# A change to a kernel

A Trainium2 kernel in raw Bass. Each change is traced through the code before it is run; then its result is given, and at the end why.

## The inputs

From the reference program:

~~~python
kernel_name = 'mk_recurrent_d2_jaxref_r8_9a9610'
~~~

The reference program's inputs, by name, type and shape:

~~~text
L0_attn_x: float32 [8, 512, 128]
L0_attn_W_dq: float32 [64, 128]
L0_attn_W_uq: float32 [128, 64]
L0_attn_W_dkv: float32 [64, 128]
L0_attn_W_uk: float32 [128, 64]
L0_attn_W_uv: float32 [128, 64]
L0_attn_W_o: float32 [128, 128]
L0_ffn_w1: float32 [8, 128, 64]
L0_ffn_b1: float32 [8, 64]
L0_ffn_w2: float32 [8, 64, 128]
L0_ffn_b2: float32 [8, 128]
L0_ffn_centroids: float32 [8, 128]
L0_ffn_w_route: float32 [8, 128]
L1_attn_Wk: float32 [64, 128]
L1_attn_bk: float32 [64]
L1_attn_Wv: float32 [128, 128]
L1_attn_bv: float32 [128]
L1_attn_Wq: float32 [64, 128]
L1_attn_bq: float32 [64]
L1_attn_gamma: float32 [128]
L1_attn_beta: float32 [128]
L1_ffn_weight: float32 [128, 128]
~~~

## The kernel

This version passes the check below. Parts that the changes do not touch are left out, as marked.

~~~python
from contextlib import ExitStack
import concourse.bass as bass
from concourse import mybir
ALU = mybir.AluOpType
ACT = mybir.ActivationFunctionType
F32 = mybir.dt.float32
BF16 = mybir.dt.bfloat16
AX_X = mybir.AxisListType.X
P = 128
HEADS, HD = 16, 8
EXPERTS, HID = 8, 64
DS = 64
VK = 128 + DS
LR = 0.01
LN_EPS = 1e-5
NORM_EPS = 1e-12
# ... lines 17 to 26 stand in the diff
UNITS = 10
ONES = 1 + 0x3F80 / 2 ** 23
LEVELS = 7
SQ = 32
IN_SQUARE = 4
A_PIECES = ("xnt", "q", "k", "logits", "gt", "m_rows0", "h0", "h1", "h2", "h3", "v", "gb0", "gb1", "gb2", "gb3", "m_rows1", "out")
C0_PIECES = ("c_xn2t", "c_kt", "c_vk", "c_gram", "lev_a1", "lev_a2", "lev_a3", "lev_a4", "lev_a5", "lev_a6",
# ... lines 34 to 71 left out
PLAN_SECOND = ("load_x", "ln1_stats", "ln1_rstd", "ln1_norm", "xnt", "q", "k", "stacks0", "stacks1")
PLAN_NEXT = ("rn", "logits", "gates", "gate_norm", "gt", "h0", "h1", "h2", "h3", "gelu", "v", "m_parts0", "m_rows0", "m_parts1")
# ... lines 74 to 76 left out
class SecondLayer:
    TILES3, TILES2 = 10, 5
    def __init__(self, tiles3, tiles2, vk, squares, small, banks):
# ... lines 80 to 83 left out
        self.diag, self.inv_sq, self.invT_sq, self.a_sq = (squares4[:, n, :].rearrange("p (i c) -> p i c", c=SQ) for n in range(4))
# ... lines 85 to 88 left out
        self.rhs, self.u_sb, self.state = squares
        self.stats, self.mv, self.vare, self.rstd = small
        self.ps_c0, self.ps_c1 = banks
class Seq:
    def __init__(self, c):
        self.c, self.parity = c, c % 2
    def count(self, per, k):
        return self.c * per + k
def head_of(grp, hh):
    return FH * (grp // FILLS) + FILLS * hh + grp % FILLS
def iteration(second, nxt, cur, prev, older, plan=PLAN):
    for step in range(1 + max(at[0] for at in plan)):
        for u in range(UNITS):
            if step < GROUPS:
                yield "unit", (cur, nxt, step, u)
            for name in plan.get((step, u), []):
                if name.startswith("fill"):
                    yield "fill", (int(name.removeprefix("fill")),)
# ... lines 107 to 110 left out
                of = second if name in PLAN_SECOND else nxt if name in PLAN_NEXT else \
                    cur if name in PLAN_CURRENT or name.startswith("last:") else older if name in PLAN_OLDER else prev
                name = name.removeprefix("last:").removeprefix("prev:")
                if of is not None:
                    yield name, (of, step) if name in ("pv0", "pv1") else (of, step - 1) if name in ("pv2", "yt") else (of,)
# ... lines 116 to 125 left out
def numbers(pieces, last_apart=False):
    table, count = {}, [0, 0]
    for piece, at in schedule():
        if piece in pieces:
            own = int(last_apart and at[0].c == SEQUENCES - 1)
            table[at[0].c, piece] = count[own]
# ... lines 132 to 138 left out
def two_layers(nc, x_in, W_dq, W_uq, W_dkv, W_uk, W_uv, W_o, w1_in, b1_in, w2_in, b2_in, cent_in, route_in,
               Wk_in, bk_in, Wv_in, bv_in, Wq_in, bq_in, gamma_in, beta_in, sign_in, out):
    SEQS, TOK, D = x_in.shape
    NT = TOK // P
    QL = W_dq.shape[0]
    KVL = W_dkv.shape[0]
    NC = EXPERTS * HID // P
    assert D == P and NT == 4 and SEQS == SEQUENCES and NC == 4
    with ExitStack() as ctx:
        def sb(name, shape, dt=F32):
            return ctx.enter_context(nc.sbuf_tensor(name, shape, dt))
# ... lines 150 to 153 left out
        ps_s = psum("ps_s", [P, 2, 512])
        ps_e = psum("ps_e", [P, 2, 512])
# ... lines 156 to 160 left out
        identb = sb("identb", [P, P], BF16)
        negmask = sb("negmask", [P, P], BF16)
        eye_sq = sb("eye_sq", [P, SQ])
        low_sq = sb("low_sq", [P, SQ])
        up_sq = sb("up_sq", [P, IN_SQUARE, SQ])
        strict = sb("strict", [P, P])
        pick = sb("pick", [MAXROW, NC, P], BF16)
# ... lines 168 to 173 stand in the diff
        uqT = sb("uqT", [QL, P])
        oT = sb("oT", [P, P])
        wqeT = sb("wqeT", [P, P])
        keffT = sb("keffT", [KVL, P])
        veff = sb("veff", [KVL, P])
        w_q = sb("w_q", [P, P])
        w_k = sb("w_k", [P, P])
# ... lines 181 to 192 left out
        b2p = sb("b2p", [MAXROW, PARTS, P], BF16)
# ... lines 194 to 204 left out
        qst = [sb(f"qst{p}", [P, HEADS, TOK], BF16) for p in range(2)]
        kst = [sb(f"kst{p}", [P, HEADS, TOK], BF16) for p in range(2)]
        vaug = sb("vaug", [P, NT, HEADS, 32])
# ... lines 208 to 212 left out
        xnT = [sb(f"xnT{p}", [P, TOK]) for p in range(2)]
# ... lines 214 to 216 left out
        parts = [sb(n, [P, PARTS, TOK], BF16) for n in ("qparts", "kparts")]
        rest = [xn[:, :, :].rearrange("p i d -> p (i d)"), sb("krest", [P, TOK])[:, :]]
# ... lines 219 to 229 left out
        gparts = sb("gparts", [P, NT, PARTS, QUAD], BF16)
        gT = sb("gT", [MAXROW, TOK], BF16)
        hid = sb("hid", [P, NC, TOK])
        tG = sb("tG", [P, TOK])
        cand = sb("cand", [P, NT, HEADS, 3])
        nm = sb("nm", [P, NT, HALF_HEADS])
        nmrest = sb("nmrest", [P, NT, HALF_HEADS])
# ... lines 237 to 242 stand in the diff
        def tile3(t):
            return t.rearrange("p (i d) -> p i d", i=NT)
        small = (stats, mv, vare, rstd)
        body = SecondLayer([tile3(sb(f"second{n}", [P, TOK])[:, :]) for n in range(SecondLayer.TILES3)],
                           [sb(f"second_flat{n}", [P, TOK])[:, :] for n in range(SecondLayer.TILES2)],
                           sb("vk", [P, NT, VK])[:, :, :], [sb(n, [P, P])[:, :] for n in ("rhs", "u_sb", "state")], small,
                           (ps_c0[:, :], ps_c1[:, :]))
        done = [t[:, 2 * n:2 * n + 2, :].bitcast(F32) for t in (qst[0], kst[0]) for n in range(HEADS // 2)]
        small = [[None, sb(f"last_{n}", shape)] for n, shape in (
            ("stats", [P, NT, 6]), ("mv", [P, NT, 2]), ("vare", [P, 2, NT]), ("rstd", [P, 2, NT]))]
        last = SecondLayer([t.rearrange("p a (x d) -> p (a x) d", d=P) for t in done[:SecondLayer.TILES3]],
                           [t.rearrange("p a c -> p (a c)") for t in done[SecondLayer.TILES3:SecondLayer.TILES3 + SecondLayer.TILES2]],
                           parts[0][:, :, :].rearrange("p r q -> p (r q)").bitcast(F32).rearrange("p (i d) -> p i d", i=NT),
                           [rest[1][:, P * n:P * n + P] for n in range(3)], small, (ps_s[:, 0, :], ps_s[:, 1, :]))
# ... lines 257 to 263 stand in the diff
        s_filled s_emptied e_filled e_emptied
        stats0 stats1 mv0 mv1 var0 var1 rstd0 rstd1 norm0 norm1 norm2
        ss_ready ssm_ready rn_ready hi_ready mid_ready parts_ready
        cos_ready top_ready keep_ready dlt_ready ex_ready gm_ready gsum_ready grec_ready gate_ready
        ghi_ready grest_ready gmid_ready gparts_ready gelu_ready tg_ready
        nm_ready mhi_ready mrest_ready mmid_ready mparts_ready
        rden_ready attg_ready x1_ready y3_filled early_ready sy_ready
        diag_ready dtmp_ready inv1_ready invt_ready pair_ready blocks_ready turned_ready tf_ready syg_ready out_ready""".split()
        S = {n: sem(n) for n in names}
        second_names = """c0_filled c0_emptied c1_filled c1_emptied stats1 mv1 var1 rstd1 norm1 norm2
        diag_ready dtmp_ready inv1_ready invt_ready pair_ready blocks_ready turned_ready tf_ready syg_ready out_ready stored""".split()
        body.S = S
        last.S = {n: sem("last_" + n) for n in second_names}
        def second_layer(b):
            return (last, Seq(0)) if b.c == SEQS - 1 else (body, b)
# ... lines 279 to 283 left out
        def half_bank(bank, lv, a):
            return bank[:, :].rearrange("p (i n a w) -> p i n a w", i=NT, a=2, w=1 << lv)[:, :, :, a, :]
        def bcast(ap, axis, n):
            ap = ap.unsqueeze(axis)
            shape = list(ap.shape)
            shape[axis] = n
            return ap.to_broadcast(shape)
        def run(pieces):
            for name, at in schedule():
                if name in pieces:
                    pieces[name](*at)
# ... lines 295 to 300 left out
        loads = [
            (w2s[:, :, :], w2_in.rearrange("(c a) f d -> (a f) c d", a=2))] + [
            (b2f[QUAD * r:QUAD * r + PARTS * EXPERTS, :], bcast(b2_in, 0, PARTS)) for r in range(PARTS)] + [
            (vkrow[:, 0:P], row(bv_in)), (vkrow[:, P:P + DS], row(bk_in))]
        late_loads = [
            (nat["o"][:, :], W_o), (nat["uv"][:, :], W_uv), (nat["wk"][:, :], Wk_in), (nat["wq"][:, :], Wq_in), (nat["wv"][:, :], Wv_in),
            (nat["sg"][:, :], sign_in)]
        zero_loads = [
            (vecs[0:NC, :], b1_in.rearrange("(c a) f -> c (a f)", a=2)), (vecs[NC:NC + 1, :], row(gamma_in)),
            (vecs[NC + 1:NC + 2, :], row(beta_in)), (vecs[NC + 2:NC + 3, DS:P], row(bk_in)), (vecs[NC + 3:NC + 4, DS:P], row(bq_in))]
        Q_LOADED, K_LOADED, LATE_LOADED = 16 * len(q_loads), 16 * len(k_loads), 16 * len(late_loads)
# ... lines 312 to 317 stand in the diff
            for dst, src in k_loads:
# ... lines 319 to 324 stand in the diff
            def dram(view, b):
                return view[b.c]
            def load_residual(b):
                after(sp, S["x1_ready"], b.count(1, 0))
                sp.dma_start(x_res[:, :, :], dram(x_view, b)).then_inc(S["res_loaded"], 16)
            def load_x(b):
                sp.wait_ge(S["parts_ready"], b.count(2, -1))
                sp.dma_start(xn[:, :, :], dram(x_view, b)).then_inc(S["x_loaded"], 16)
            def write_parts(b, n):
                after(sp, S[f"stack_loaded1_{b.parity}"], 16 * STACK_DMAS * (b.c // 2))
# ... lines 335 to 337 left out
                for r, ready in enumerate(("hi_ready", "mid_ready", "parts_ready")):
                    for t in tensors:
                        sp.wait_ge(S[ready], b.count(2, t + 1))
                        to = (q_scratch[b.parity][:, r], k_scratch[b.parity][r])[t]
                        sp.dma_start(to.rearrange("d h q -> h d q"), parts[t][:, r, :]).then_inc(S["scratch_written"], 16)
            def load_stacks(b, half):
                heads = slice(HALF_HEADS * half, HALF_HEADS * (half + 1))
                span = slice(HALF_HEADS * TOK * half, HALF_HEADS * TOK * (half + 1))
# ... lines 346 to 357 stand in the diff
            def m_rows(b, half):
                sp.wait_ge(S["a_emptied"], A_NUMBER[b.c, f"m_rows{half}"] + 1)
                after(sp, S["mrow_loaded"], b.count(32, 16 * half))
                sp.dma_start(max_scratch, mrow[:, :]).then_inc(S["mscratch_written"], 16)
                sp.wait_ge(S["mscratch_written"], b.count(32, 16 * half + 16))
                sp.dma_start(qst[b.parity][PAIRS:SROWS, HALF_HEADS * half:HALF_HEADS * (half + 1), :].rearrange("r h q -> r (h q)"),
                             max_scratch.rearrange("(r h) q -> r h q", r=PARTS)[:, 0:HALF_HEADS, :].rearrange("r h q -> r (h q)"),
                             max_dma_last_dim=4096).then_inc(S["mrow_loaded"], 16)
# ... lines 366 to 371 stand in the diff
            def c_out(b):
                r, o = second_layer(b)
                if b.c == SEQS - 1:
                    return store_last(b, slice(NT - 1, NT), 2)
                sp.wait_ge(r.S["out_ready"], o.count(1, 1))
                sp.dma_start(dram(out_view, b), r.out_sb[:, :, :]).then_inc(r.S["stored"], 16)
            def store_last(b, tiles, n):
                sp.wait_ge(last.S["out_ready"], n)
                sp.dma_start(dram(out_view, b)[:, tiles, :], last.out_sb[:, tiles, :]).then_inc(last.S["stored"], 16)
            run({"gb0": load_residual, "load_x": load_x, "q": lambda b: write_parts(b, 0), "k": lambda b: write_parts(b, 1),
# ... lines 382 to 384 left out
            sp.wait_ge(body.S["stored"], 16 * (SEQS - 1))
            sp.wait_ge(last.S["stored"], 32)
        @block.gpsimd
        def _(pool):
            g = nc.gpsimd
            steps = [0]
            def chain(ins):
                steps[0] += 1
                ins.then_inc(S["mask_step"], 1)
                pool.wait_ge(S["mask_step"], steps[0])
            chain(g.memset(ident[:, :], 0.0))
            chain(g.affine_select(out=ident[:, :], in_=ident[:, :], compare_op=ALU.not_equal, fill=1.0, base=0,
                                  pattern=[[-1, P]], channel_multiplier=1))
            g.tensor_copy(identb[:, :], ident[:, :]).then_inc(S["const_ready"], 1)
            chain(g.memset(vecs[:, :], 0.0))
# ... lines 400 to 412 stand in the diff
                chain(g.memset(cand[:, :, :, :], -3e38))
                chain(g.memset(mparts[:, :, :, :], 0.0))
                chain(g.memset(gparts[:, :, :, :], 0.0))
                g.memset(gT[:, :], 0.0).then_inc(S["const_ready"], 1)
            def centroids():
                pool.wait_ge(S["cent_ss_ready"], 1)
                chain(g.tensor_scalar(cent_rn[:, 0:1], cent_ss[:, :], NORM_EPS * NORM_EPS, None, ALU.max))
                g.tensor_tensor(cent_rn[:, 1:2], cent_rn[:, 0:1], halfpow[0:EXPERTS, 0, 0:1], ALU.pow).then_inc(S["cent_rn_ready"], 1)
            def masks():
                chain(g.memset(vaug[:, :, :, :], 0.0))
                for odd in range(FILLS):
                    chain(g.memset(vaug[:, :, odd:HEADS:FILLS, FW * odd + HD:FW * odd + HD + 1], 1.0))
                chain(g.memset(pick[:, :, :], 0.0))
                for r in range(PARTS):
                    chain(g.affine_select(out=pick[:, :, :].rearrange("p c (a f) -> p c a f", a=2),
                                          in_=pick[:, :, :].rearrange("p c (a f) -> p c a f", a=2),
                                          compare_op=ALU.not_equal, fill=1.0, base=-EXPERTS * r,
                                          pattern=[[-2, NC], [-1, 2], [0, HID]], channel_multiplier=1))
                pool.sem_inc(S["masks_ready"], 1)
            def masks2():
                chain(g.memset(strict[:, :], 1.0))
                chain(g.affine_select(out=strict[:, :], in_=strict[:, :], compare_op=ALU.is_gt, fill=0.0, base=0,
                                      pattern=[[1, P]], channel_multiplier=-1))
                full = body.hn
                low = full[:, 0, :].rearrange("p (n a) -> p n a", a=2)[:, :, 0]
                chain(g.memset(full[:, :, :], 0.0))
                chain(g.memset(low, 1.0))
                chain(g.affine_select(out=low, in_=low, compare_op=ALU.is_equal, fill=0.0, base=-1,
                                      pattern=[[-2, P // 2]], channel_multiplier=1))
                for n in range(P // SQ):
                    sq = slice(SQ * n, SQ * n + SQ)
                    chain(g.tensor_copy(low_sq[sq, :], full[sq, 0, sq]))
                    chain(g.tensor_copy(eye_sq[sq, :], ident[sq, sq]))
                chain(g.memset(full[:, :, :], 0.0))
                for lv in range(1, IN_SQUARE + 1):
# ... lines 448 to 450 left out
                    chain(g.memset(second, 1.0))
                    chain(g.affine_select(out=second, in_=second, compare_op=ALU.is_ge, fill=0.0, base=0,
                                          pattern=[[-2 * w, nb], [0, w]], channel_multiplier=1))
                    chain(g.affine_select(out=second, in_=second, compare_op=ALU.is_ge, fill=0.0, base=w - 1,
                                          pattern=[[2 * w, nb], [0, w]], channel_multiplier=-1))
                for n in range(P // SQ):
                    sq = slice(SQ * n, SQ * n + SQ)
                    chain(g.tensor_copy(up_sq[sq, :, :], full[sq, :, sq]))
                chain(g.memset(body.invT, 0.0))
                chain(g.memset(body.inv_lo, 0.0))
                pool.sem_inc(S["masks_ready"], 1)
            def ln_rstd(n, b):
                r, o = second_layer(b) if n else (body, b)
# ... lines 464 to 491 left out
            def gates(b):
                pool.wait_ge(S["gate_ready"], b.count(1, 1))
                def rows(n):
                    return gparts[:, :, :, EXPERTS * n:EXPERTS * (n + 1)]
                g.tensor_copy(rows(0), bcast(gate[:, :, :], 2, PARTS)).then_inc(S["ghi_ready"], 1)
# ... lines 497 to 499 left out
                g.tensor_copy(rows(1), bcast(grest[:, :, :], 2, PARTS)).then_inc(S["gmid_ready"], 1)
                pool.wait_ge(S["gmid_ready"], b.count(1, 1))
                g.tensor_tensor(rows(2), bcast(grest[:, :, :], 2, PARTS), rows(1), ALU.subtract).then_inc(S["gparts_ready"], 1)
            def m_parts(b, half):
                H = HALF_HEADS
# ... lines 505 to 516 left out
            def x1_piece(b):
                p = b.parity
# ... lines 519 to 526 left out
            def c_gram(b):
                r, o = second_layer(b)
                pool.wait_ge(r.S["diag_ready"], o.count(P // SQ, P // SQ))
                g.tensor_tensor(r.a_sq, r.diag, bcast(low_sq[:, :], 1, NT), ALU.mult).then_inc(r.S["dtmp_ready"], 1)
                pool.wait_ge(r.S["dtmp_ready"], o.count(1, 1))
                g.tensor_tensor(r.inv_sq, bcast(eye_sq[:, :], 1, NT), r.a_sq, ALU.subtract).then_inc(r.S["inv1_ready"], 1)
                g.tensor_tensor(r.pair_up[:, 0, :, :], r.diag, bcast(up_sq[:, 0, :], 1, NT), ALU.mult).then_inc(r.S["pair_ready"], 1)
                more = IN_SQUARE - 1
                g.tensor_tensor(r.pair_up[:, 1:, :, :], bcast(r.diag, 1, more), bcast(up_sq[:, 1:, :], 2, NT), ALU.mult)\
                    .then_inc(r.S["pair_ready"], 1)
            def c_out(b):
# ... lines 538 to 547 left out
                g.tensor_tensor(r.out_sb[:, :, :], x1[b.parity][:, :, :], r.syg[:, :, :], ALU.add).then_inc(r.S["out_ready"], 1)
            def c_ffn(b):
# ... lines 550 to 556 left out
                g.tensor_tensor(last.out_sb[:, :, :], x1[b.parity][:, :, :], last.syg[:, :, :], ALU.add).then_inc(S["early_ready"], 1)
            def zero_state(b):
                pool.wait_ge(S["e_filled"], b.count(GROUPS * UNITS, 0))
                g.memset(last.state, 0.0)
# ... lines 561 to 568 left out
        def _(pe):
            mm, tr = nc.tensor.matmul, nc.tensor.transpose
            pe.wait_ge(S["const_ready"], 1)
            done = [0]
            def prep(ins):
                done[0] += 1
                ins.then_inc(S["prep_pe"], 1)
            def ready(n):
                pe.wait_ge(S["prep_out"], n)
            def before_maxima():
                pe.wait_ge(S["const_ready"], 4)
                keep_busy(8)
            def keep_busy(n):
                for _ in range(n):
                    mm(ps_e[:, 1, :].rearrange("p (a c) -> p a c", c=P), identb[:, :], bcast(identb[:, :], 1, 4), start=True, stop=True,
                       skip_group_check=True)
            def weights():
                keep_busy(7)
                pe.wait_ge(S["q_loaded"], Q_LOADED)
                prep(tr(ps_s[0:QL, 0, 0:P], nat["uq"][:, :], ident[:, :]))
                keep_busy(1)
                ready(1)
                prep(mm(ps_s[:, 1, 0:P], uqT[:, :], nat["dq"][:, :], start=True, stop=True))
                prep(mm(ps_e[:, 0, 0:P], nat["dq"][:, :], uqT[:, :], start=True, stop=True))
# ... lines 593 to 595 left out
                prep(mm(ps_c0[0:KVL, 0:P], nat["uk"][:, :], wqeT[:, :], start=True, stop=True))
                keep_busy(3)
            def weight_k():
                ready(4)
                prep(mm(ps_c1[:, 0:P], nat["dkv"][:, :], keffT[:, :], start=True, stop=True))
            def prepare():
                pe.wait_ge(S["loaded"], LOADED)
# ... lines 603 to 606 left out
                pe.wait_ge(S["expert_loaded"], 16)
            def prepare2():
# ... lines 609 to 613 left out
                prep(tr(ps_v[:, 0:P], nat["wv"][:, :], ident[:, :]))
                prep(mm(ps_e[:, 0, 0:VK], ones_row[:, :], vkrow[:, :], start=True, stop=True))
            def prepare3():
                ready(14)
                prep(mm(ps_c0[0:KVL, 0:P], nat["uv"][:, :], oT[:, :], start=True, stop=True))
            def prepare4():
                ready(17)
                prep(mm(ps_c1[:, 0:P], nat["dkv"][:, :], veff[:, :], start=True, stop=True))
            def settle():
                pe.wait_ge(S["masks_ready"], 2)
                pe.wait_ge(S["ones_loaded"], 32)
                ready(PREP_OUT)
            def a_fill(b, n):
                after(pe, S["a_emptied"], A_NUMBER[b.c, n])
            def c0_fill(b, n):
                r, o = second_layer(b)
                after(pe, r.S["c0_emptied"], C0_NUMBER[b.c, n])
            def c1_fill(b, n):
                r, o = second_layer(b)
                after(pe, r.S["c1_emptied"], C1_NUMBER[b.c, n])
            def tok(i):
                return slice(i * P, (i + 1) * P)
            def xnt(b):
                a_fill(b, "xnt")
                pe.wait_ge(S["norm0"], b.count(NT, NT))
                for i in range(NT):
                    last = tr(ps_a[:, tok(i)], x_tile(b)[:, i, :], ident[:, :])
# ... lines 641 to 643 left out
            def qk(b, n):
                bank = ps_a
                if b.c == 0 and n == 1:
                    bank = ps_v
# ... lines 648 to 650 left out
                mm(bank[:, :], (w_q, w_k)[n][:, :], xnT[b.parity][:, :], start=True, stop=True).then_inc(S["a_filled"], 1)
                if b.c == 0 and n == 1:
                    keep_busy(3)
            def v(b):
# ... lines 655 to 657 left out
                for i in range(NT):
                    last = mm(ps_a[:, tok(i)], xnT[b.parity][:, tok(i)], w_v[:, :], start=True, stop=True)
                last.then_inc(S["a_filled"], 1)
            def logits(b):
# ... lines 662 to 664 left out
                for i in range(NT):
                    last = mm(ps_a[:, 16 * i:16 * i + 16], xnT[b.parity][:, tok(i)], rwT[:, :], start=True, stop=True)
                last.then_inc(S["a_filled"], 1)
            def gt(b):
                a_fill(b, "gt")
                pe.wait_ge(S["gparts_ready"], b.count(1, 1))
                for i in range(NT):
                    last = tr(ps_a[:, :].bitcast(BF16)[0:MAXROW, tok(i)],
                              gparts[:, i, :, :].rearrange("p r e -> p (r e)"), identb[:, :])
                last.then_inc(S["a_filled"], 1)
            def h(b, c):
                a_fill(b, f"h{c}")
                mm(ps_a[:, :], w1s[:, 2 * c:2 * c + 2, :].rearrange("p e f -> p (e f)"), xnT[b.parity][:, :], start=True, stop=True)\
# ... lines 678 to 680 left out
            def gb(b, c):
                a_fill(b, f"gb{c}")
                mm(ps_a[:, :], pick[:, c, :], gT[:, :], start=True, stop=True).then_inc(S["a_filled"], 1)
            def out_piece(b):
                a_fill(b, "out")
                pe.wait_ge(S["b2_ready"], PARTS)
                for i in range(NT):
                    for c in range(NC):
                        mm(ps_a[:, tok(i)], hid[:, c, tok(i)], w2s[:, c, :], start=(i == 0 and c == 0), stop=False,
                           skip_group_check=True)
                    last = mm(ps_a[:, tok(i)], gT[:, tok(i)], b2s[:, :], start=False, stop=True, skip_group_check=True)
                last.then_inc(S["a_filled"], 1)
            def m_rows(b, half):
                a_fill(b, f"m_rows{half}")
                pe.wait_ge(S["mparts_ready"], b.count(2, half + 1))
                for i in range(NT):
                    last = tr(ps_a[:, :].bitcast(BF16)[0:PARTS * 32, tok(i)],
                              mparts[:, i, :, :].rearrange("p r h -> p (r h)"), identb[:, :])
                last.then_inc(S["a_filled"], 1)
            def unit(cur, nxt, grp, u):
                if nxt is not None:
                    s_unit(nxt, grp, u)
                if cur is not None:
                    e_unit(cur, grp, u)
                else:
                    keep_busy(1)
            def e_unit(b, grp, u):
                q, k = qst[b.parity], kst[b.parity]
                bank = u % 2
                after(pe, S["e_emptied"], b.count(GROUPS * UNITS, UNITS * grp + u - 1))
                if grp % 2 == 0 and u == 0:
                    pe.wait_ge(S["mrow_loaded"], b.count(32, 8 * grp + 16))
# ... lines 713 to 727 stand in the diff
                bank = u % 2
                after(pe, S["s_emptied"], b.count(GROUPS * UNITS, UNITS * grp + u - 1))
# ... lines 730 to 742 stand in the diff
                if piece == 0:
                    after(pe, S["v_emptied"], b.count(2 * FILLS, 2 * (grp // FILLS)))
                    if grp == 0:
                        pe.wait_ge(S["v_ready"], b.count(1, 1))
                        pe.wait_ge(S["a_emptied"], A_NUMBER[b.c, "v"] + 1)
                pe.wait_ge(S["e_emptied"], b.count(GROUPS * UNITS, UNITS * grp + (4, 8, 10)[piece]))
                for j, u0, at in (((0, 0, 0),), ((1, 4, 0), (3, 4, 384)), ((2, 8, 0),))[piece]:
                    for hh in range(GH):
                        u, o = (u0 + hh, at) if j != 2 else (u0 + hh // 2, 256 * (hh % 2))
                        last = mm(ps_v[32 * hh:32 * hh + 32, P * j:TOK], vaug[:, j, head_of(grp, hh), :],
                                  prob[:, u, o:o + TOK - P * j], start=(j == 0 and grp % FILLS == 0),
                                  stop=(j == 2 and grp % FILLS == FILLS - 1), skip_group_check=True)
                last.then_inc(S["pv_used"], 1)
            def yt(b, grp):
                if grp % FILLS < FILLS - 1:
                    return
                pe.wait_ge(S["v_emptied"], b.count(2 * FILLS, 2 * (grp // FILLS) + 1))
                for i in range(NT):
                    last = tr(ps_v[:, tok(i)], yT[:, tok(i)], ident[:, :])
                last.then_inc(S["yt_filled"], 1)
            def c_xn2t(b):
# ... lines 764 to 766 left out
                for i in range(NT):
                    last = tr(r.ps_c0[:, tok(i)], r.xn2[:, i, :], ident[:, :])
                last.then_inc(r.S["c0_filled"], 1)
            def c_ht(b):
# ... lines 771 to 773 left out
                for i in range(NT):
                    last = tr(r.ps_c1[:, tok(i)], r.hn[:, i, :], ident[:, :])
                last.then_inc(r.S["c1_filled"], 1)
            def c_kt(b):
# ... lines 778 to 780 left out
                mm(r.ps_c0[:, :], wkT[:, :], r.hT[:, :], start=True, stop=True).then_inc(r.S["c0_filled"], 1)
            def c_qt(b):
                r, o = second_layer(b)
                c1_fill(b, "c_qt")
                mm(r.ps_c1[:, :], wqT[:, :], r.hT[:, :], start=True, stop=True).then_inc(r.S["c1_filled"], 1)
            def c_vk(b):
                r, o = second_layer(b)
                for bank, fill, filled, n in ((r.ps_c0, c0_fill, "c0_filled", "c_vk"), (r.ps_c1, c1_fill, "c1_filled", "c_vk")):
                    fill(b, n)
                    for m in range(2):
                        i = m if bank is r.ps_c0 else 2 + m
                        last = mm(bank[:, VK * m:VK * (m + 1)], r.hT[:, tok(i)], wvk[:, :], start=True, stop=True)
                    last.then_inc(r.S[filled], 1)
            def c_gram(b):
                r, o = second_layer(b)
                c0_fill(b, "c_gram")
                for i in range(NT):
                    last = mm(r.ps_c0[:, tok(i)], r.kT[:, tok(i)], r.kT[:, tok(i)], start=True, stop=True)
                last.then_inc(r.S["c0_filled"], 1)
                c1_fill(b, "c_gram")
                for i in range(NT):
                    last = mm(r.ps_c1[:, tok(i)], r.kT[:, tok(i)], r.qT[:, tok(i)], start=True, stop=True)
                last.then_inc(r.S["c1_filled"], 1)
            def squares(bank, lhsT, rhs, at):
                for i in range(NT):
                    for row, col in at:
                        last = mm(bank[SQ * col:SQ * col + SQ, SQ * i:SQ * i + SQ], lhsT(row, col, i), rhs[SQ * row:SQ * row + SQ, i, :],
                                  start=True, stop=True, skip_group_check=True)
# ... lines 809 to 812 left out
            H = 2 * SQ
            def lev_a(b, lv):
# ... lines 815 to 824 left out
                else:
                    pe.wait_ge(r.S["blocks_ready"], blocks_moved(b))
                    pe.wait_ge(r.S["turned_ready"], o.count(P // SQ, P // SQ))
                    for i in range(NT):
                        last = mm(r.ps_c0[H:P, H * i:H * i + H], r.gram[0:H, i, H:P], r.inv_lo[0:H, i, :], start=True, stop=True,
                                  skip_group_check=True)
# ... lines 831 to 834 left out
            def lev_d(b, lv):
# ... lines 836 to 848 left out
                else:
                    for i in range(NT):
                        last = mm(r.ps_c1[0:H, H * i:H * i + H], r.a_hi[H:P, i, :], r.invT[H:P, i, H:P], start=True, stop=True,
                                  skip_group_check=True)
                    last.then_inc(r.S["c1_filled"], 1)
            def c_ffn(b):
# ... lines 855 to 857 left out
                for i in range(NT):
                    last = mm(r.ps_c1[:, tok(i)], r.xn2T[:, tok(i)], sgT[:, :], start=True, stop=True)
                last.then_inc(r.S["c1_filled"], 1)
            def y_tile(b, c):
# ... lines 862 to 864 left out
                return r.ps_c1[:, tok(c)], c == 0
            def c_r(b, c):
                r, o = second_layer(b)
                c0_fill(b, f"c_r{c}")
                mm(r.ps_c0[:, 0:P], r.kT[:, tok(c)], r.state[:, :], start=True, stop=True).then_inc(r.S["c0_filled"], 1)
                y, fresh = y_tile(b, c)
                mm(y, r.qT[:, tok(c)], r.state[:, :], start=fresh, stop=False, skip_group_check=True)
            def c_u(b, c):
# ... lines 873 to 877 left out
                mm(r.ps_c0[:, 0:P], r.invT[:, c, :], r.vk[:, 0, 0:P] if c == 0 else r.rhs[:, :], start=True, stop=True)\
                    .then_inc(r.S["c0_filled"], 1)
            def c_y(b, c):
# ... lines 881 to 884 left out
                if c < NT - 1:
                    mm(r.ps_c0[:, 0:P], r.vk[:, c, VK - P:VK], r.u_sb[:, :], start=True, stop=True).then_inc(r.S["c0_filled"], 1)
                y, fresh = y_tile(b, c)
                last = mm(y, r.kq[:, c, :], r.u_sb[:, :], start=(c == 0), stop=True, skip_group_check=True)
# ... lines 889 to 892 left out
            pieces = {"xnt": xnt, "q": lambda b: qk(b, 0), "k": lambda b: qk(b, 1), "v": v, "logits": logits, "gt": gt,
                      "out": out_piece, "m_rows0": lambda b: m_rows(b, 0), "m_rows1": lambda b: m_rows(b, 1), "pv0": lambda b, grp: pv(b, grp, 0), "pv1": lambda b, grp: pv(b, grp, 1), "pv2": lambda b, grp: pv(b, grp, 2), "yt": yt, "c_xn2t": c_xn2t, "c_ht": c_ht, "c_kt": c_kt,
# ... lines 895 to 905 left out
            run(pieces | {"unit": unit, "weights": weights, "prepare": prepare, "prepare2": prepare2, "prepare3": prepare3, "prepare4": prepare4,
                          "settle": settle, "weight_k": weight_k, "busy": before_maxima, "fill": keep_busy})
        @block.scalar
        def _(act):
# ... lines 910 to 914 left out
            def prep(n, dst, src, scale=None):
                act.wait_ge(S["prep_pe"], n)
                (copy(dst, src) if scale is None else nc.scalar.mul(dst, src, scale)).then_inc(S["prep_out"], 1)
            def weights():
                act.wait_ge(S["cent_loaded"], 16)
                af(cent_sq[:, :], nat["cent"][:, :], ACT.Square, accum_out=cent_ss[:, :]).then_inc(S["cent_ss_ready"], 1)
                prep(1, uqT[:, :], ps_s[0:QL, 0, 0:P])
                prep(2, wqeT[:, :], ps_s[:, 1, 0:P])
                prep(3, w_q[:, :], ps_e[:, 0, 0:P], 1.0 / sqrt_hd)
# ... lines 924 to 926 left out
            def prepare():
                act.wait_ge(S["loaded"], LOADED)
                act.wait_ge(S["route_loaded"], 16)
                act.wait_ge(S["cent_rn_ready"], 1)
                nc.scalar.mul(rw[0:EXPERTS, :], nat["cent"][:, :], cent_rn[:, 1:2]).then_inc(S["prep_out"], 1)
                prep(6, vecT[:, :], ps_c0[:, 0:NC + 4])
                act.wait_ge(S["prep_out"], 7)
                nc.scalar.mul(bq_lr[:, :], vecT[:, NC + 3:NC + 4], LR).then_inc(S["prep_out"], 1)
                prep(7, rwT[:, :], ps_c1[:, 0:2 * EXPERTS])
            def prepare2():
                act.wait_ge(S["const_ready"], 4)
# ... lines 938 to 941 left out
                af(sgT[:, :], ps_c1[:, P:2 * P], ACT.Sign).then_inc(S["prep_sign"], 1)
                act.wait_ge(S["prep_sign"], 1)
                nc.scalar.mul(sgT[:, :], sgT[:, :], 0.5).then_inc(S["prep_out"], 1)
                prep(12, wvk[:, 0:P], ps_v[:, 0:P])
                prep(13, vkbias[:, :], ps_e[:, 0, 0:VK])
# ... lines 947 to 958 left out
            def xnt(b):
                a_full(b, "xnt")
                copy(xnT[b.parity][:, :], ps_a[:, :]).then_inc(S["a_emptied"], 1)
            def split_hi(b, n):
                a_full(b, ("q", "k")[n])
                after(act, S["scratch_written"], 16 * b.count(WRITE_DMAS, 0))
# ... lines 965 to 969 left out
            def v(b):
# ... lines 971 to 975 left out
                copy(vaug[:, :, 0:HEADS:FILLS, 0:HD], by_turn[:, :, :, 0, :]).then_inc(S["v_ready"], 1)
                copy(vaug[:, :, 1:HEADS:FILLS, FW:FW + HD], by_turn[:, :, :, 1, :]).then_inc(S["a_emptied"], 1)
# ... lines 978 to 980 left out
            def gt(b):
                a_full(b, "gt")
                copy(gT[:, :], ps_a[:, :].bitcast(BF16)[0:MAXROW, 0:TOK]).then_inc(S["a_emptied"], 1)
# ... lines 984 to 993 left out
            def m_rows(b, half):
                a_full(b, f"m_rows{half}")
                after(act, S["mscratch_written"], b.count(32, 16 * half))
                copy(mrow[:, :], ps_a[:, :].bitcast(BF16)[0:PARTS * 32, 0:TOK]).then_inc(S["a_emptied"], 1)
            def unit(cur, nxt, grp, u):
                if cur is None:
                    return
                act.wait_ge(S["e_filled"], cur.count(GROUPS * UNITS, UNITS * grp + u + 1))
                if u in (0, 4, 8):
                    after(act, S["pv_used"], cur.count(3 * GROUPS, 3 * (grp - 1) + u // 4 + 1))
                af(prob[:, u, :], ps_e[:, u % 2, :], ACT.Exp).then_inc(S["e_emptied"], 1)
            def pv(b, grp):
                if grp != FILLS - 1:
                    return
                act.wait_ge(S["pv_used"], b.count(3 * GROUPS, 3 * grp + 3))
# ... lines 1009 to 1025 left out
            def c_gram(b):
                r, o = second_layer(b)
                c0_full(b, "c_gram")
                for n in range(P // SQ):
                    sq = slice(SQ * n, SQ * n + SQ)
                    nc.scalar.mul(r.diag[sq, :, :], r.ps_c0[sq, :].rearrange("p (i d) -> p i d", i=NT)[:, :, sq], LR).then_inc(r.S["diag_ready"], 1)
# ... lines 1032 to 1067 left out
        def _(dve):
            vec = nc.vector
            def prepare():
                dve.wait_ge(S["loaded"], LOADED)
                vec.tensor_scalar(w2s[:, :, :], w2s[:, :, :], 0.5, None, ALU.mult).then_inc(S["prep_out2"], 1)
                vec.tensor_scalar(b2r[:, 0, :], b2f[:, :], 0.5, None, ALU.mult).then_inc(S["prep_out2"], 1)
                dve.wait_ge(S["prep_out2"], 2)
                vec.tensor_copy(b2p[:, 0, :], b2r[:, 0, :]).then_inc(S["prep_out2"], 1)
                dve.wait_ge(S["prep_out2"], 3)
                vec.tensor_tensor(b2r[:, 1, :], b2r[:, 0, :], b2p[:, 0, :], ALU.subtract).then_inc(S["prep_out2"], 1)
                dve.wait_ge(S["prep_out2"], 4)
                vec.tensor_copy(b2p[:, 1, :], b2r[:, 1, :]).then_inc(S["prep_out2"], 1)
                dve.wait_ge(S["prep_out2"], 5)
                vec.tensor_tensor(b2p[:, 2, :], b2r[:, 1, :], b2p[:, 1, :], ALU.subtract).then_inc(S["prep_out2"], 1)
                dve.wait_ge(S["prep_out2"], 6)
                for r in range(PARTS):
                    vec.tensor_copy(b2s[QUAD * r:QUAD * (r + 1), :], b2p[QUAD * r:QUAD * (r + 1), r, :]).then_inc(S["b2_ready"], 1)
            def before_maxima():
                dve.wait_ge(S["const_ready"], 4)
            def settle():
                dve.wait_ge(S["masks_ready"], 2)
                dve.wait_ge(S["prep_out"], PREP_OUT)
# ... lines 1090 to 1097 left out
            def ln_stats(n, b):
                r, o = second_layer(b) if n else (body, b)
# ... lines 1100 to 1102 left out
                else:
                    dve.wait_ge(S["x1_ready"], b.count(1, 1))
                    src = x1[b.parity]
# ... lines 1106 to 1112 left out
            def ln_norm(n, b):
                r, o = second_layer(b) if n else (body, b)
                src, dst = ((x_tile(b), x_tile(b)), (x1[b.parity], r.xn2), (x1[b.parity], r.hn))[n]
# ... lines 1116 to 1124 left out
            def split_rest(b, n):
                dve.wait_ge(S["hi_ready"], b.count(2, n + 1))
                after(dve, S["parts_ready"], b.count(2, 0))
                bank = ps_v if b.c == 0 and n == 1 else ps_a
                vec.tensor_tensor(rest[n], bank[:, :], parts[n][:, 0, :], ALU.subtract).then_inc(S["a_emptied"], 1)
# ... lines 1130 to 1134 left out
            def logits(b):
# ... lines 1136 to 1138 left out
                vec.tensor_tensor(coss[:, :, :], lg[:, :, 0:EXPERTS], bcast(rn[:, :], 2, EXPERTS), ALU.mult).then_inc(S["cos_ready"], 1)
# ... lines 1140 to 1144 left out
            def gates(b):
# ... lines 1146 to 1148 left out
                vec.tensor_tensor(keep[:, :, :], logit[:, :, :], top8[:, :, 1:2].to_broadcast([P, NT, EXPERTS]), ALU.is_ge)\
                    .then_inc(S["keep_ready"], 1)
            def gate_norm(b):
# ... lines 1152 to 1159 left out
                vec.tensor_tensor(gate[:, :, :], gm[:, :, :], bcast(grec[:, :], 2, EXPERTS), ALU.mult).then_inc(S["gate_ready"], 1)
# ... lines 1161 to 1169 left out
            def unit(cur, nxt, mgrp, u):
                if nxt is None:
                    return
                i, keys, hds = S_UNIT[u]
# ... lines 1174 to 1177 left out
                vec.tensor_reduce(cand[:, i, h0:h0 + FILLS * (len(hds) - 1) + 1:FILLS, S_SLOT[u]],
                                  ps_s[:, u % 2, :].rearrange("p (a c) -> p a c", a=len(hds)), AX_X, ALU.max)\
# ... lines 1180 to 1185 left out
            def pv(b, grp):
                if grp == GROUPS - 1:
                    dve.wait_ge(S["pv_used"], b.count(3 * GROUPS, 3 * grp + 3))
                    vec.tensor_copy(yT[:, :], ps_v[:, :]).then_inc(S["v_emptied"], 1)
            def yt(b, grp):
                fill = grp // FILLS
                if grp % FILLS < FILLS - 1:
                    return
                dve.wait_ge(S["yt_filled"], b.count(FILLS, fill + 1))
# ... lines 1195 to 1199 left out
                dve.wait_ge(S["rden_ready"], b.count(FILLS, fill + 1))
                w = FH * HD
                vec.tensor_tensor(att[:, :, w * fill:w * (fill + 1)].rearrange("p i (h d) -> p i h d", h=FH), y[:, :, :, 0:HD],
                                  bcast(rden[:, :, :], 3, HD), ALU.mult).then_inc(S["v_emptied"], 1)
# ... lines 1204 to 1222 left out
            def lev_d(b, lv):
                r, o = second_layer(b)
                H = P // 2
                def bank(t, rows, width):
                    return t[rows, 0:NT * width].rearrange("p (i c) -> p i c", c=width)
                if lv <= IN_SQUARE:
                    c0_full(b, f"lev_d{lv}")
                    vec.tensor_tensor(r.inv_sq, r.inv_sq, bank(r.ps_c0, slice(0, P), SQ), ALU.subtract).then_inc(r.S["c0_emptied"], 1)
                    dve.wait_ge(r.S["c0_emptied"], C0_NUMBER[b.c, f"lev_d{lv}"] + 1)
                    squares_turned(r)
                elif lv == IN_SQUARE + 1:
                    c0_full(b, f"lev_d{lv}")
                    rows = slice(SQ, 2 * SQ)
                    vec.tensor_scalar(r.inv_lo[rows, :, 0:SQ], bank(r.ps_c0, rows, SQ), -1.0, None, ALU.mult).then_inc(r.S["c0_emptied"], 1)
                    c1_full(b, f"lev_d{lv}")
                    rows = slice(0, SQ)
                    vec.tensor_scalar(r.invT[rows, :, SQ:2 * SQ], bank(r.ps_c1, rows, SQ), -1.0, None, ALU.mult).then_inc(r.S["invt_ready"], 1)
                    rows = slice(H, H + SQ)
                    vec.tensor_scalar(r.invT[rows, :, H + SQ:P], bank(r.ps_c1, rows, SQ), -1.0, None, ALU.mult).then_inc(r.S["c1_emptied"], 1)
                else:
                    c1_full(b, f"lev_d{lv}")
                    vec.tensor_scalar(r.invT[0:H, :, H:P], bank(r.ps_c1, slice(0, H), H), -1.0, None, ALU.mult).then_inc(r.S["c1_emptied"], 1)
# ... lines 1245 to 1260 left out
            def x1_piece(b):
# ... lines 1262 to 1268 left out
                vec.tensor_tensor(x1[b.parity][:, :, :], x_res[:, :, :], att[:, :, :], ALU.add).then_inc(S["x1_ready"], 1)
# ... lines 1270 to 1280 left out
            def c_y(b, c):
                r, o = second_layer(b)
                if c == 0:
                    c0_full(b, f"c_y{c}")
                    vec.tensor_copy(r.state[DS:P, :], r.ps_c0[DS:P, 0:P]).then_inc(r.S["c0_emptied"], 1)
                elif c < NT - 1:
                    c0_full(b, f"c_y{c}")
                    vec.tensor_tensor(r.state[DS:P, :], r.state[DS:P, :], r.ps_c0[DS:P, 0:P], ALU.add).then_inc(r.S["c0_emptied"], 1)
# ... lines 1289 to 1309 left out
S_UNIT = [(i, (P * i, P * i + P), (0, 1, 2, 3)) for i in range(4)] + [
# ... lines 1311 to 1334 left out
~~~

## The check

Each version is built for the chip and then run in the instruction-level simulator with its race detector on. The run must end, and the outputs must be finite and agree with the reference within bounds. A version can fail by a data race, a semaphore race, a deadlock, NaN or inf, wrong values, a read of memory that it has not written, or a refusal by the build. The simulator fills memory that was never written with NaN and refuses most reads of bytes that still belong to an earlier tile.

## Change 1, to the kernel above

~~~diff
--- before.py
+++ after.py
@@ -17,10 +17,12 @@
 NEG = -1e30
 PARTS = 3
 QUAD = 32
-STACK_DMAS, WRITE_DMAS = 6, 6
+STACK_DMAS, WRITE_DMAS = 7, 6
 PAIRS = PARTS * PARTS * HD
 MAXROW = 96
 SROWS = PAIRS + PARTS
+MROWS = 128 - SROWS
+EVEN = 48
 HALF_HEADS = 8
 GROUPS, GH = 4, 4
 FILLS, FH, FW = 2, 8, 16
@@ -168,6 +170,7 @@
         halfpow = sb("halfpow", [P, 2, 4])
         ones_row = sb("ones_row", [1, P])
         ones_bf = sb("ones_bf", [PARTS, TOK], BF16)
+        zeros_bf = sb("zeros_bf", [PARTS, TOK], BF16)
         nat = {n: sb("nat_" + n, s) for n, s in (
             ("dq", [QL, P]), ("uq", [P, QL]), ("dkv", [KVL, P]), ("uk", [P, KVL]), ("uv", [P, KVL]), ("o", [P, P]),
             ("wk", [DS, P]), ("wv", [P, P]), ("wq", [DS, P]), ("sg", [P, P]), ("cent", [EXPERTS, P]))}
@@ -237,6 +240,7 @@
         mparts = sb("mparts", [P, NT, PARTS, 32], BF16)
         mrow = sb("mrow", [PARTS * 32, TOK], BF16)
         prob = sb("prob", [P, UNITS, 512])
+        q_pad, k_pad = (prob[0:MROWS, 0, 256 * n:256 * n + 256].bitcast(BF16) for n in range(2))
         yT = sb("yT", [P, TOK])
         rden = sb("rden", [P, NT, FH])
         att = sb("att", [P, NT, P])
@@ -257,7 +261,7 @@
         max_scratch = nc.dram_tensor("max_scratch", (PARTS * 32, TOK), BF16).ap()
         q_scratch = nc.dram_tensor("q_scratch", (2, HD, PARTS, HEADS, TOK), BF16).ap()
         k_scratch = nc.dram_tensor("k_scratch", (2, PARTS, HD, HEADS, TOK), BF16).ap()
-        names = """expert_loaded const_ready mask_step loaded ones_ready ones_loaded prep_pe prep_out prep_out2 prep_sign small_zeroed b2_ready
+        names = """expert_loaded pad_ready pads_loaded0 pads_loaded1 zeros_ready const_ready mask_step loaded ones_ready ones_loaded prep_pe prep_out prep_out2 prep_sign small_zeroed b2_ready
         q_loaded k_loaded cent_loaded route_loaded second_loaded late_loaded cent_ss_ready cent_rn_ready masks_ready
         x_loaded res_loaded scratch_written stack_loaded0_0 stack_loaded1_0 stack_loaded0_1 stack_loaded1_1 mscratch_written mrow_loaded stored
         a_filled a_emptied c0_filled c0_emptied c1_filled c1_emptied pv_used yt_filled v_emptied v_ready
@@ -312,6 +316,12 @@
         LOADED = 16 * (len(loads) + len(zero_loads))
         @block.sync
         def _(sp):
+            def load_pads(p):
+                few = MROWS - EVEN
+                sp.wait_ge(S["pad_ready"], 2)
+                for st, pad in ((qst[p], q_pad), (kst[p], k_pad)):
+                    sp.dma_start(st[SROWS + few:P, :, :], bcast(pad[few:MROWS, :], 1, HEADS)).then_inc(S[f"pads_loaded{p}"], 16)
+                    sp.dma_start(st[SROWS:SROWS + few, :, :], bcast(pad[0:few, :], 1, HEADS)).then_inc(S[f"pads_loaded{p}"], 16)
             sp.dma_start(xn[:, :, :], x_view[0]).then_inc(S["x_loaded"], 16)
             for dst, src in q_loads:
                 sp.dma_start(dst, src).then_inc(S["q_loaded"], 16)
@@ -319,6 +329,7 @@
                 sp.dma_start(dst, src).then_inc(S["k_loaded"], 16)
             sp.dma_start(att[:, :, :], x_view[1]).then_inc(S["second_loaded"], 16)
             sp.dma_start(w1s[:, :, :], w1_in.rearrange("e d f -> d e f")).then_inc(S["expert_loaded"], 16)
+            load_pads(0)
             sp.wait_ge(S["small_zeroed"], 1)
             for dst, src in zero_loads + loads:
                 sp.dma_start(dst, src).then_inc(S["loaded"], 16)
@@ -346,12 +357,14 @@
                 loaded = S[f"stack_loaded{half}_{b.parity}"]
                 after(sp, S["e_filled"], b.count(GROUPS * UNITS, GROUPS * UNITS * (half - 3) // 2))
                 sp.wait_ge(S["scratch_written"], 16 * b.count(WRITE_DMAS, WRITE_DMAS))
+                sp.wait_ge(S["zeros_ready"], 1)
                 q_rows = q_scratch[b.parity].rearrange("d r h q -> (d r) (h q)")[:, span]
                 k_rows = k_scratch[b.parity].rearrange("s d h q -> (s d) (h q)")[:, span]
                 n3 = PARTS * HD
                 for s in range(PARTS):
                     sp.dma_start(qst[b.parity][n3 * s:n3 * s + n3, heads, :].rearrange("p h q -> p (h q)"), q_rows,
                                  max_dma_last_dim=1024).then_inc(loaded, 16)
+                sp.dma_start(qst[b.parity][PAIRS:SROWS, heads, :], bcast(zeros_bf[:, :], 1, HALF_HEADS)).then_inc(loaded, 16)
                 for r in range(PARTS):
                     sp.dma_start(kst[b.parity][r:PAIRS:PARTS, heads, :].rearrange("p h q -> p (h q)"), k_rows,
                                  max_dma_last_dim=1024).then_inc(loaded, 16)
@@ -366,6 +379,7 @@
             def load_late():
                 for dst, src in late_loads:
                     sp.dma_start(dst, src).then_inc(S["late_loaded"], 16)
+                load_pads(1)
                 sp.wait_ge(S["ones_ready"], 1)
                 for p in range(2):
                     sp.dma_start(kst[p][PAIRS:SROWS, :, :], bcast(ones_bf[:, :], 1, HEADS)).then_inc(S["ones_loaded"], 16)
@@ -400,13 +414,16 @@
             chain(g.memset(b2f[:, :], 0.0))
             chain(g.memset(vkrow[:, :], 0.0))
             g.memset(halfpow[:, :, :], -0.5).then_inc(S["small_zeroed"], 1)
-            chain(g.memset(body.state, 0.0))
-            chain(g.memset(ones_row[:, :], 1.0))
-            g.memset(ones_bf[:, :], 1.0).then_inc(S["ones_ready"], 1)
+            g.memset(zeros_bf[:, :], 0.0).then_inc(S["zeros_ready"], 1)
+            chain(g.memset(negmask[:, :], 0.0))
+            chain(g.affine_select(out=negmask[:, :], in_=negmask[:, :], compare_op=ALU.is_ge, fill=NEG, base=0,
+                                  pattern=[[-1, P]], channel_multiplier=1))
+            for pad, of in ((q_pad, identb), (k_pad, negmask)):
+                g.tensor_copy(pad.rearrange("p (i c) -> p i c", c=P), bcast(of[0:MROWS, :], 1, NT)).then_inc(S["pad_ready"], 1)
             def constants():
-                chain(g.memset(negmask[:, :], 0.0))
-                chain(g.affine_select(out=negmask[:, :], in_=negmask[:, :], compare_op=ALU.is_ge, fill=NEG, base=0,
-                                      pattern=[[-1, P]], channel_multiplier=1))
+                chain(g.memset(body.state, 0.0))
+                chain(g.memset(ones_row[:, :], 1.0))
+                g.memset(ones_bf[:, :], 1.0).then_inc(S["ones_ready"], 1)
                 for n, t in enumerate((wkT[:, 0:DS], wqT[:, 0:DS])):
                     g.memset(t, 0.0).then_inc(S["const_ready"], 1)
                     pool.wait_ge(S["const_ready"], n + 2)
@@ -713,15 +730,18 @@
                 todo = [(u, 0, 0)] if u < 4 else [(u - 4, 1, 0), (u - 4, 3, 384)] if u < 8 else \
                     [(2 * (u - 8), 2, 0), (2 * (u - 8) + 1, 2, 256)]
                 if u < 4:
-                    diag = ps_e[:, bank, 0:P].rearrange("p (a c) -> p a c", a=1)
+                    diag = ps_e[:, bank, MROWS:P].rearrange("p (a c) -> p a c", a=1)
                 else:
                     step = 384 if u < 8 else 256
-                    diag = ps_e[:, bank, :].rearrange("p (a c) -> p a c", c=P)[:, 0:step // P + 1:step // P, :]
-                mm(diag, negmask[:, :], bcast(identb[:, :], 1, len(todo)), start=True, stop=False, skip_group_check=True)
+                    diag = ps_e[:, bank, :].rearrange("p (a c) -> p a c", c=P)[:, 0:step // P + 1:step // P, MROWS:P]
+                mm(diag, negmask[:, :], bcast(identb[:, MROWS:P], 1, len(todo)), start=True, stop=False, skip_group_check=True)
                 for hh, j, at in todo:
                     hd = head_of(grp, hh)
-                    last = mm(ps_e[:, bank, at:at + TOK - P * j], k[0:SROWS, hd, tok(j)], q[0:SROWS, hd, P * j:TOK],
+                    last = mm(ps_e[:, bank, at:at + P], k[:, hd, tok(j)], q[:, hd, tok(j)],
                               start=False, stop=True, skip_group_check=True)
+                    if j < NT - 1:
+                        last = mm(ps_e[:, bank, at + P:at + TOK - P * j], k[0:SROWS, hd, tok(j)], q[0:SROWS, hd, P * (j + 1):TOK],
+                                  start=False, stop=True, skip_group_check=True)
                 last.then_inc(S["e_filled"], 1)
             def s_unit(b, grp, u):
                 q, k = qst[b.parity], kst[b.parity]
@@ -730,13 +750,17 @@
                 if grp % 2 == 0 and u == 0:
                     pe.wait_ge(S[f"stack_loaded{grp // 2}_{b.parity}"], 16 * STACK_DMAS * (b.c // 2 + 1))
                 i, keys, hds = S_UNIT[u]
+                if b.c < 2 and grp == 0 and u == 0:
+                    pe.wait_ge(S[f"pads_loaded{b.parity}"], 64)
+                rows = P if u < NT else PAIRS
                 for n, hh in enumerate(hds):
                     w = keys[1] - keys[0]
                     hd = head_of(grp, hh)
-                    last = mm(ps_s[:, bank, w * n:w * (n + 1)], q[0:PAIRS, hd, tok(i)], k[0:PAIRS, hd, keys[0]:keys[1]],
+                    last = mm(ps_s[:, bank, w * n:w * (n + 1)], q[0:rows, hd, tok(i)], k[0:rows, hd, keys[0]:keys[1]],
                               start=(n == 0), stop=True, skip_group_check=True)
                 if u < NT:
-                    last = mm(ps_s[:, bank, :].rearrange("p (a c) -> p a c", a=GH), identb[:, :], bcast(negmask[:, :], 1, GH),
+                    last = mm(ps_s[:, bank, :].rearrange("p (a c) -> p a c", a=GH)[:, :, MROWS:P], identb[:, :],
+                              bcast(negmask[:, MROWS:P], 1, GH),
                               start=False, stop=True, skip_group_check=True)
                 last.then_inc(S["s_filled"], 1)
             def pv(b, grp, piece):
~~~

### Trace

1. Hunks in order.
 - Constants: STACK_DMAS 6 to 7, new MROWS = 128 - SROWS, EVEN = 48.
 - New SBUF `zeros_bf` [3, TOK] BF16.
 - `q_pad`, `k_pad` are views of `prob[0:MROWS, 0, ...]`.
 - Semaphores `pad_ready`, `pads_loaded0`, `pads_loaded1`, `zeros_ready`.
 - sp: `load_pads(p)` writes `qst[p]`, `kst[p]` rows SROWS to P; it is called early for 0 and in `load_late` for 1.
 - `load_stacks`: waits `zeros_ready`, adds a zero DMA to q rows PAIRS:SROWS.
 - Pool: `negmask` and the pads are built early; `body.state`, `ones_row`, `ones_bf` move into `constants`.
 - PE `e_unit`: mask matmul narrowed to MROWS:P, diagonal matmul over 128 rows, rest split off.
 - PE `s_unit`: wait on the pads, 128 rows for u < NT, narrowed mask matmul.

2. Numbers. PAIRS = 3*3*8 = 72, SROWS = 75, MROWS = 53, few = 5. `st[80:128]` takes `pad[5:53]` (48 rows) and `st[75:80]` takes `pad[0:5]`. Row 75+r holds pad row r in both stacks, so the rows match. Each view holds 256 fp32 = 512 BF16, which is P * NT. The copy has shape [53, 4, 128] on both sides. Four DMAs of 16 give 64, as in `pe.wait_ge(S[f"pads_loaded{b.parity}"], 64)`.

3. Is the mask the same in S? Row r contributes `identb[r, query] * negmask[r, key]`, thus negmask[query, key] for query < 53. The matmul with `negmask[:, MROWS:P]` covers keys 53 to 127 for all queries. For query >= 53 and key < 53 the mask is 0, since key < query. For query < 53 and key >= 53 it is added twice, about -2e30, finite and still masked in a maximum. All cases are covered.

4. Is it the same in E? The output is [key, query]. Pad rows give negmask[query, key] for query < 53; `mm(diag, negmask[:, :], bcast(identb[:, MROWS:P]...` gives it for 53 and above. These halves are disjoint and complete. Diag widths: 75 columns on both sides, with the repeat equal to `len(todo)`.

5. Is accumulation sound now that the starting matmul covers only part of the bank? The Trainium skill's PSUM page says that `first_mm` clears the written bits over the whole 2 KiB bank on the quadrants touched, here all four. Columns 0:53 then meet clear bits and are overwritten; 53:128 meet set bits and are added to. Off-diagonal columns: j=0 writes 128:512 from q 128:512; j=1 writes 128:384 from q 256:512; j=2 writes 128 columns after `at`; j=3 has none. Every column is written once with products, none twice.

6. Stack counts. The loop of 3, the new DMA and the loop of 3 make 7 = STACK_DMAS; the wait for c = 0 is 112. The zero DMA has shape [3, 8, 512] on both sides. Could it overwrite maxima that E of sequence c-2 still reads? `after(sp, S["e_filled"], ...)` gives 40c-60 for half 0 and 40c-40 for half 1, which are the ends of those halves. The later `m_rows` write follows `a_emptied`, hence the maxima, hence the S matmuls that waited on the stack. Zeros are in place for S and maxima for E.

7. Pads inside `prob`: can Exp overwrite them while `load_pads(1)` reads? `unit` calls `s_unit(nxt, ...)` before `e_unit(cur, ...)`. For cur = 0, nxt = 1, grp 0, u 0, PE waits for `pads_loaded1` at 64 and only then issues the E matmul whose `e_filled` admits `af(prob[:, u, :]`. `load_pads(0)` is waited for in the same way one iteration earlier. The alias closes on that wait.

8. Pool order. Is `identb` complete when the pad copy reads it? Its own increment is not awaited, but chained instructions behind it are, and partitions 0:53 are read by the same cores that wrote them. `negmask` is chained. `zeros_ready` and `pad_ready` come from Pool before any wait on sp, so sp cannot stall on them for ever. The `const_ready` sequence stays 1, 2, 3, 4; `ones_row` precedes 4. The lines of `prepare2` on PE that wait are left out.

9. New reads in `s_unit` for u < NT: `q[0:rows, ...]` and `k[0:rows, ...]` with rows = 128. Who writes each row range of `kst[p]`?
 - 0:72: the stack DMAs, awaited by `stack_loaded`.
 - 75:128: the pads, awaited at 64.
 - 72:75: only `sp.dma_start(kst[p][PAIRS:SROWS, :, :], bcast(ones_bf[:, :], 1, HEADS)).then_inc(S["ones_loaded"], 16)`.

 Zeros in q do not excuse this: 0 times NaN is NaN, and a read against a DMA write is a race whatever the product.

10. Which wait orders row 72:75? `s_unit` awaits `s_emptied`, `stack_loaded`, `pads_loaded`. `before_maxima` awaits `const_ready` 4, which covers Pool's memset of `ones_bf` and not the DMA. The only printed wait on `ones_loaded` is in `settle`, at 32. Before the change only E read those k rows, and E of sequence 0 starts an iteration after S of sequence 0. The place of `settle` in the schedule is left out. It also demands `masks_ready` 2 and PREP_OUT, the end of all preparation, while the separate piece `busy` is `before_maxima`; that split points to `settle` standing after the first maxima.

11. Could the stack wait imply the ones? If `load_late` is issued before the stacks, both are on the sp queue. The skill's DMA page says that completion is not FIFO per issuing engine, so the shared queue alone does not show that the ones landed. `pads_loaded1` does not help either: the ones DMAs come after `load_pads(1)`, and sequence 0 waits for `pads_loaded0`. Nothing printed in the S path orders the ones DMA before the read.

12. Remaining places: `last` uses `qst[0]`, `kst[0]` as scratch at the end, when padded parity 0 is no longer needed. `zeros_bf` costs 1 KiB per partition; the total cannot be formed. Operands of the new matmuls are BF16 from partition 0, legal.

13. Weighing. Mask arithmetic, bank bits, counts and the `prob` alias hold. The open place is `k[72:75]` read by the first S units without a wait on `ones_loaded`. If `settle` stands after them, the race detector should meet an unordered DMA write and PE read; NaN would follow only if the DMA were really late. A pass remains possible if `settle` precedes the first S unit. The forecast is a data race on `kst` rows 72 to 74.

Verdict before the run: it fails with a data race (chance of passing: 38 in 100).

### Result

The version read memory that it had not written, or went out of bounds.

~~~text
RuntimeError: Attempt to read data for sbuf tensor kst0 (id: 63) accessed memory that's partially uninitialized
~~~

## Trying a fix

Steps 9 and 10 found this: `kst0` in the message is `kst[0]`, whose rows 72 to 74 the 128-row S matmul reads before the `ones_bf` DMA lands. The repair loads the ones early and waits for 32, since an S wait on `load_late` could close a cycle.

~~~diff
--- before.py
+++ after.py
@@ -331,4 +331,7 @@
             sp.dma_start(w1s[:, :, :], w1_in.rearrange("e d f -> d e f")).then_inc(S["expert_loaded"], 16)
             load_pads(0)
+            sp.wait_ge(S["ones_ready"], 1)
+            for p in range(2):
+                sp.dma_start(kst[p][PAIRS:SROWS, :, :], bcast(ones_bf[:, :], 1, HEADS)).then_inc(S["ones_loaded"], 16)
             sp.wait_ge(S["small_zeroed"], 1)
             for dst, src in zero_loads + loads:
@@ -381,7 +384,4 @@
                     sp.dma_start(dst, src).then_inc(S["late_loaded"], 16)
                 load_pads(1)
-                sp.wait_ge(S["ones_ready"], 1)
-                for p in range(2):
-                    sp.dma_start(kst[p][PAIRS:SROWS, :, :], bcast(ones_bf[:, :], 1, HEADS)).then_inc(S["ones_loaded"], 16)
             def c_out(b):
                 r, o = second_layer(b)
@@ -416,4 +416,5 @@
             g.memset(halfpow[:, :, :], -0.5).then_inc(S["small_zeroed"], 1)
             g.memset(zeros_bf[:, :], 0.0).then_inc(S["zeros_ready"], 1)
+            g.memset(ones_bf[:, :], 1.0).then_inc(S["ones_ready"], 1)
             chain(g.memset(negmask[:, :], 0.0))
             chain(g.affine_select(out=negmask[:, :], in_=negmask[:, :], compare_op=ALU.is_ge, fill=NEG, base=0,
@@ -424,5 +425,4 @@
                 chain(g.memset(body.state, 0.0))
                 chain(g.memset(ones_row[:, :], 1.0))
-                g.memset(ones_bf[:, :], 1.0).then_inc(S["ones_ready"], 1)
                 for n, t in enumerate((wkT[:, 0:DS], wqT[:, 0:DS])):
                     g.memset(t, 0.0).then_inc(S["const_ready"], 1)
@@ -753,4 +753,5 @@
                 if b.c < 2 and grp == 0 and u == 0:
                     pe.wait_ge(S[f"pads_loaded{b.parity}"], 64)
+                    pe.wait_ge(S["ones_loaded"], 32)
                 rows = P if u < NT else PAIRS
                 for n, hh in enumerate(hds):
~~~

The first S unit now waits for both ones DMAs, 2 times 16, so rows 72 to 74 hold ones for both parities. The DMAs depend only on Pool's early memset, which waits on nothing from sp, so no cycle forms, and no SBUF is added. A left-out early use of `kst[1]`, or a second fault behind the first, remains possible but looks unlikely. Chance of passing: 77 in 100.

The patched version passed the check.

The run confirms the cause; the patched version was not run on a chip. The patch cures the fault and keeps the widened matmul. Sequence 0 also waits for the `kst[1]` ones, as both DMAs share `ones_loaded`. The place of `load_late`, behind the feared cycle, was a guess. "depend only on Pool's early memset" is false: `sp.wait_ge(S["pad_ready"], 2)` stands before them, also served by Pool.

## Why change 1 failed

The deciding rule is the check's own: a matmul's read of never-written memory is refused, whatever value it would be multiplied by. Before the change the S matmul stopped at `k[0:PAIRS, ...]`, row 71.

On a chip the order is missing too. The matching q rows are zero, so finite leftovers add nothing, while a NaN or infinity would spoil the score. Actual harm is unclear and not run.

The trace in hindsight. The error is in step 13: "the race detector should meet an unordered DMA write and PE read; NaN would follow only if the DMA were really late". It left out the check's separate refusal of unwritten bytes, which step 9 was already circling with "0 times NaN is NaN".

The printed code leaned towards lateness. The ones DMA stands after all `late_loads` and `load_pads(1)`, and the change moved the memset of `ones_bf` to a later place, in `constants`, while the first S unit of sequence 0 waits for its stacks and for the early pads, but not for the ones. So a read before the first write deserved first rank. The 38 percent for a pass was also generous after step 10 had noted that `settle` demands the end of all preparation.

The recounted figures hold: 53 pad rows, 7 stack DMAs, 64 for the pads, and the thresholds 40c-60 and 40c-40. The patched version keeps all of them and passed.

To carry over. When a matmul is widened to more partitions, list the writer and the awaited semaphore for every row range it newly reads, including rows whose partner operand is zero. If one range has no wait and its first write is issued late, rank a read of unwritten memory ahead of a race.
